# A change to a kernel

A Trainium2 kernel in raw Bass. Each change is traced through the code before it is run; then its result is given, and at the end why.

## The inputs

From the reference program:

~~~python
kernel_name = 'mk_seq_preln_d1_jaxref_r8_ea6a46'
_drawn_inputs = setup_inputs
def setup_inputs(seed: int=0):
    np.random.seed(seed)
    _w = jnp.asarray
    def _L0_attn_setup():
        import jax, jax.numpy as jnp
        import numpy as np
        NQ, NKV, HD, SW = (32, 8, 64, 64)
        QM = NQ // NKV
        def _rope_tables(L):
            inv_freq = (1.0 / 1024.0) ** jnp.linspace(0.0, 1.0, HD // 4)
            inv_freq = jnp.concatenate([inv_freq, jnp.zeros(HD // 4)])
            theta = jnp.arange(L, dtype=jnp.float32)[:, None] * inv_freq[None, :]
            return (jnp.cos(theta), jnp.sin(theta))
        def _apply_rope(x, cos, sin):
            x1, x2 = jnp.split(x, 2, axis=-1)
            return jnp.concatenate([x1 * cos + x2 * sin, -x1 * sin + x2 * cos], axis=-1)
        key = jax.random.key(seed)
        k1, k2, k3 = jax.random.split(key, 3)
        B, L, D = (1, 256, 256)
        x = jax.random.normal(k1, (B, L, D), jnp.float32)
        W_qkv = jax.random.normal(k2, (D, (NQ + 2 * NKV) * HD), jnp.float32) * 0.02
        W_out = jax.random.normal(k3, (NQ * HD, D), jnp.float32) * 0.02
        s = jnp.zeros((1, NKV, QM), jnp.float32)
        return {'x': x, 'W_qkv': W_qkv, 'W_out': W_out, 's': s}
    _L0_attn_in = _L0_attn_setup()
    def _L0_ffn_setup():
        import math
        import jax, jax.numpy as jnp
        import numpy as np
        NUM_EXPERTS = 8
        TOP_K = 2
        CAP_FACTOR = 1.25
        D_MODEL = 256
        D_HIDDEN = 1024
        B, S = (4, 256)
        key = jax.random.key(seed)
        ks = jax.random.split(key, 6)
        x = jax.random.normal(ks[0], (B, S, D_MODEL), dtype=jnp.float32)
        gating_w = jax.random.normal(ks[1], (D_MODEL, NUM_EXPERTS), dtype=jnp.float32) * (1.0 / math.sqrt(D_MODEL))
        w1 = jax.random.normal(ks[2], (NUM_EXPERTS, D_MODEL, D_HIDDEN), dtype=jnp.float32) * (1.0 / math.sqrt(D_MODEL))
        b1 = jnp.zeros((NUM_EXPERTS, D_HIDDEN), dtype=jnp.float32)
        w2 = jax.random.normal(ks[3], (NUM_EXPERTS, D_HIDDEN, D_MODEL), dtype=jnp.float32) * (1.0 / math.sqrt(D_HIDDEN))
        b2 = jnp.zeros((NUM_EXPERTS, D_MODEL), dtype=jnp.float32)
        return {'x': x, 'gating_w': gating_w, 'w1': w1, 'b1': b1, 'w2': w2, 'b2': b2}
    _L0_ffn_in = _L0_ffn_setup()
    _d = {'L0_attn_x': _L0_attn_in['x'], 'L0_attn_W_qkv': _L0_attn_in['W_qkv'], 'L0_attn_W_out': _L0_attn_in['W_out'], 'L0_attn_s': _L0_attn_in['s'], 'L0_ffn_gating_w': _L0_ffn_in['gating_w'], 'L0_ffn_w1': _L0_ffn_in['w1'], 'L0_ffn_b1': _L0_ffn_in['b1'], 'L0_ffn_w2': _L0_ffn_in['w2'], 'L0_ffn_b2': _L0_ffn_in['b2']}
    _x0 = _d['L0_attn_x']
    _d['L0_attn_x'] = jax.random.normal(jax.random.fold_in(jax.random.key(seed), 1), (4, 512, 256), dtype=_x0.dtype)
    del _x0
    return _d
def setup_inputs(seed=0):
    import zlib
    import numpy as np
    out = dict(_drawn_inputs(seed))
    spreads = {'L0_attn_s': (0.0, 0.1), 'L0_ffn_b1': (0.0, 0.1), 'L0_ffn_b2': (0.0, 0.1)}
    factors = {}
    for name, (base, spread) in spreads.items():
        noise = np.random.default_rng([zlib.crc32(name.encode()), seed]).standard_normal(out[name].shape)
        drawn = base * np.exp(spread * noise) if base else spread * noise
        out[name] = jnp.asarray(drawn.astype(out[name].dtype))
    for name, factor in factors.items():
        out[name] = (out[name] * factor).astype(out[name].dtype)
    return out
~~~

## The kernel

This version passes the check below. Parts that the changes do not touch are left out, as marked.

~~~python
from contextlib import ExitStack
import concourse.bass as bass
from concourse import mybir
from concourse.alu_op_type import AluOpType as ALU
F32 = mybir.dt.float32
F32R = mybir.dt.float32r
U32 = mybir.dt.uint32
ACT = mybir.ActivationFunctionType
AX = mybir.AxisListType.X
P = 128
B, L, D = 4, 512, 256
T = B * L
TILES = T // P
TPB = L // P
KC = D // P
NKV, QM, HD = 8, 4, 64
NQ = NKV * QM
GROUPS = B * NKV
BAND = 64
GW = QM * HD + 2 * HD
RH = HD // 4
PAIRS = QM // 2
UNITS = QM * TPB
E, HID, CAP, TOPK = 8, 1024, 640, 2
HC = HID // P
SLOTT = CAP // P
HALF = CAP // 2
EPS = 1e-5
SCALE = HD ** -0.5
MASKED = -3.0e38
NOWHERE = 1.0e6
LAG = 4
RING = 8
def moe_layer(nc, x, w_qkv, w_out, sink, gate_w, w1, b1, w2, b2, rope, out):
# ... lines 35 to 58 stand in the diff
        before = sb("before", [P, P])
        ones = sb("ones", [P, P])
        iota8 = sb("iota8", [P, E])
# ... lines 62 to 71 left out
        placed = sb("placed", [P, E])
# ... lines 73 to 81 left out
        s_const = sem("s_const")
        s_x_in = [sem(f"s_x_in{b}") for b in range(B)]
        s_w0_in = sem("s_w0_in")
        s_wo_in = sem("s_wo_in")
        s_sink_in = sem("s_sink_in")
        s_weights_in = sem("s_weights_in")
# ... lines 88 to 95 left out
        s_ln = sem("s_ln")
        s_sink = sem("s_sink")
        s_denom = sem("s_denom")
        s_place = sem("s_place")
# ... lines 100 to 102 left out
        s_passed = sem("s_passed")
        s_var = sem("s_var")
# ... lines 105 to 112 stand in the diff
        s_split = sem("s_split")
        s_qk_turned = sem("s_qk_turned")
# ... lines 115 to 125 left out
        s_recip_sb = sem("s_recip_sb")
        s_pv = sem("s_pv")
        s_heads = sem("s_heads")
        s_y = sem("s_y")
        s_residual = sem("s_residual")
        s_zero_rows = sem("s_zero_rows")
# ... lines 132 to 156 left out
        s_hidden_lo = sem("s_hidden_lo")
        s_expert = sem("s_expert")
        s_expert_sb = sem("s_expert_sb")
        s_expert_out = sem("s_expert_out")
        s_gathered = [sem("s_gathered0"), sem("s_gathered1")]
# ... lines 162 to 174 stand in the diff
        sink_cur = sb("sink_cur", [P, 2, QM], c=actx)
        sink_neg = sb("sink_neg", [P, 2, QM], c=actx)
        qk_sb = [sb(f"qk_sb{i}", [P, GW - HD], c=actx) for i in range(2)]
        v_next = sb("v_next", [P, TPB, HD], c=actx)
        rot_a = sb("rot_a", [P, (QM + 1) * 2 * RH], c=actx)
        rot_b = sb("rot_b", [P, (QM + 1) * 2 * RH], c=actx)
        qk_split = [sb(f"qk_split{i}", [P, 6 * P], F32R, c=actx) for i in range(2)]
# ... lines 182 to 188 stand in the diff
        sink_arg = sb("sink_arg", [P, UNITS], c=actx)
        sink_exp = sb("sink_exp", [P, UNITS], c=actx)
# ... lines 191 to 198 stand in the diff
        w2_raw = sb("w2_raw", [P, HC, D], c=mctx)
        b1_rows = sb("b1_rows", [E * HC, P], c=mctx)
        b1_sb = sb("b1_sb", [P, E, HC], c=mctx)
# ... lines 202 to 222 left out
        def start_ahead(eng, name):
            for s in AHEAD[name]:
                eng.sem_inc(s, 1)
        def later(n):
            return not isinstance(n, int) or n > 0
        def plain(eng):
# ... lines 229 to 242 stand in the diff
                    step(n, g, j, int(nxt), b)
                if prev:
# ... lines 245 to 250 left out
        def all_periods(eng, step, route):
# ... lines 252 to 261 left out
            with eng.Fori(0, NKV // 2 - 2) as i:
                for k in range(2):
                    period(step, i * 2 + (GROUPS - NKV + 2 + k), k)
            period(step, GROUPS - 2, 0)
            period(step, GROUPS - 1, 1, nxt=False)
# ... lines 267 to 304 stand in the diff
            sp.wait_ge(s_residual, 2 * GROUPS + 1)
            sp.dma_start(b1_rows[:, :], b1.rearrange("e (c p) -> (e c) p", p=P)).then_inc(s_bias_in, 16)
# ... lines 307 to 309 left out
            sp.wait_ge(s_scattered, 16 * TILES * TOPK)
            def slots_in(e):
                sp.dma_start(slots[:, :, :], slot_rows[bass.ds(e * CAP, CAP), :]
                             .rearrange("(p j) d -> p j d", j=SLOTT)).then_inc(s_slots_in, 16)
# ... lines 314 to 339 left out
        def _(pool):
            start_ahead(pool, "pool")
            steps = [0]
            def own(ins):
                steps[0] += 1
                ins.then_inc(s_pool, 1)
                pool.wait_ge(s_pool, steps[0])
            own(nc.gpsimd.memset(identity[:, :], 0.0))
            nc.gpsimd.affine_select(out=identity[:, :], in_=identity[:, :], compare_op=ALU.not_equal, fill=1.0,
# ... lines 349 to 364 stand in the diff
                q = g * TPB + t
                pool.wait_ge(s_proj_out, q + 1)
                if later(q - 1):
                    pool.wait_ge(s_qk_turned, q - 1)
                src, dst = qk_sb[t % 2], qk_split[t % 2]
# ... lines 370 to 376 left out
                base = before_group + q * ROT_STEPS
# ... lines 378 to 402 left out
            def group(g, j, routed=None):
                for t in range(TPB):
                    split(g, t)
                    if routed is not None:
                        scatter(routed, t)
                keep_v(g, j)
            def scatter(b, t):
# ... lines 410 to 412 left out
                for k in range(TOPK):
                    c = t * TOPK + k
                    nc.gpsimd.indirect_dma_start(
                        slot_rows, bass.IndirectOffsetOnAxis(ap=scatter_idx[:, c:c + 1], axis=0),
                        xn2[:, t, :], None, bounds_check=E * CAP - 1, oob_is_err=False).then_inc(s_scattered, 16)
# ... lines 418 to 423 left out
            nc.gpsimd.affine_select(out=before[:, :], in_=before[:, :], compare_op=ALU.is_gt, fill=0.0, base=0,
# ... lines 425 to 436 stand in the diff
            with pool.Fori(0, NKV // 2 - 2) as i:
# ... lines 438 to 441 left out
            with pool.Fori(0, E) as e:
                pool.wait_ge(s_w1_hi, e + 1)
                nc.gpsimd.tensor_tensor(w1_lo[:, :, :], w1_raw[:, :, :], w1_hi[:, :, :].bitcast(F32),
                                        ALU.subtract).then_inc(s_w1_lo, 1)
                pool.wait_ge(s_w2_hi, e + 1)
                nc.gpsimd.tensor_tensor(w2_lo[:, :, :], w2_raw[:, :, :], w2_hi[:, :, :].bitcast(F32),
                                        ALU.subtract).then_inc(s_w2_lo, 1)
            pool.wait_ge(s_expert_out, 16 * E)
            for b in range(B):
                if later(b - 1):
                    pool.wait_ge(s_combined, b - 1)
                for c in range(TPB * TOPK):
                    n = b * TPB * TOPK + c
                    nc.gpsimd.indirect_dma_start(
                        gathered[b % 2][:, c, :], None, expert_rows,
# ... lines 457 to 471 stand in the diff
                if later(q - 1):
                    act.wait_ge(s_split, q - 1)
                if t == 0 and later(g):
                    act.wait_ge(s_v, g)
                nc.scalar.activation(qk_sb[t % 2][:, :], PROJ[:, 0:GW - HD], ACT.Copy)
                nc.scalar.activation(v_next[:, t, :], PROJ[:, GW - HD:GW], ACT.Copy).then_inc(s_proj_out, 1)
            def k_out(g, j, t):
                act.wait_ge(s_qk_turned, g * TPB + t + 1)
                nc.scalar.activation(k_st[j][:, :, t * P:(t + 1) * P],
                                     KTURN[:, 0:2 * P].rearrange("p (s q) -> p s q", s=2),
                                     ACT.Copy).then_inc(s_k_ready, 1)
            def act_step(n, g, j, follow, routed):
# ... lines 484 to 486 left out
                    k_out(g, j, QK_AT[n])
# ... lines 488 to 496 stand in the diff
                                         bias=neg_max[j][:, n:n + 1], scale=-1.0,
                                         accum_out=sums[j][:, n:n + 1]).then_inc(s_probs, 1)
                u = n - LAG
                if 0 <= u < UNITS and u % 2 == 1:
# ... lines 501 to 504 left out
                    nc.scalar.activation(probs_t[h][:, :, t * P:(t + 1) * P],
                                         TURN[1][:, :].rearrange("p (c q) -> p c q", c=TPB),
                                         ACT.Copy).then_inc(s_probs_t[1], 1)
                if n in SINK_AT:
                    p = SINK_AT[n]
# ... lines 510 to 531 stand in the diff
                    nc.scalar.activation(x2T[:, half * 4:half * 4 + 4, :],
                                         KTURN[:, :].rearrange("p (c q) -> p c q", c=4),
                                         ACT.Copy).then_inc(s_x2T, 1)
# ... lines 535 to 563 left out
            def relus(e, with_w2):
                act.wait_ge(s_b1, e + 2)
                for c in range(HC):
# ... lines 567 to 570 left out
                    for half in range(2):
                        ins = nc.scalar.activation(hidden[c % 2][:, half * HALF:(half + 1) * HALF],
# ... lines 573 to 584 left out
                relus(e, True)
# ... lines 586 to 620 stand in the diff
                                      QTURN[:, :].rearrange("p (h q) -> p h q", h=QM)).then_inc(s_q_ready, 1)
            def sinks(g, j):
                cols = sink_all[:, bass.ds((g % NKV) * QM, QM)]
                nc.vector.tensor_copy(sink_cur[:, j, :], cols).then_inc(s_sink, 1)
                nc.vector.tensor_scalar(sink_neg[:, j, :], cols, -1.0, None, ALU.mult).then_inc(s_sink, 1)
            def dve_step(n, g, j, follow, routed):
                if n == -1:
                    sinks(g, j)
                if 0 <= n < UNITS:
# ... lines 630 to 634 left out
                    if later(U - RING + 1):
# ... lines 636 to 642 stand in the diff
                    h, t = divmod(u, TPB)
# ... lines 644 to 657 left out
                if n in RECIP_AT:
# ... lines 659 to 664 left out
                    nc.vector.reciprocal(recip[:, 8 * p:8 * p + 8], denom[:, 8 * p:8 * p + 8]).then_inc(s_denom, 1)
# ... lines 666 to 668 left out
                    nc.vector.tensor_copy(recip_cols[:, :, :, :],
                                          recip[:, 8 * p:8 * p + 8].rearrange("p (h t) -> p t h", t=TPB)
                                          .unsqueeze(3).broadcast_to([P, TPB, 2, HD])).then_inc(s_recip, 1)
                if n in HEADS_AT:
                    p = HEADS_AT[n]
                    dve.wait_ge(s_pv, 2 * g + p + 1 + 1)
# ... lines 675 to 681 stand in the diff
                    if later(2 * g):
                        dve.wait_ge(s_residual, 2 * g + 1)
                    rows = x_sb[:, bass.ds((g // NKV) * TPB + 2 * half, 2), :]
                    nc.vector.tensor_tensor(rows, rows, PROJ[:, :].rearrange("p (t d) -> p t d", t=2),
# ... lines 686 to 708 stand in the diff
                    plain(dve)
                    ln(nc.vector.bn_stats(stats[:, t, :], x_sb[:, bass.ds(b * TPB + t, 1), :]
                                          .rearrange("p a d -> p (a d)")), 2 * t + 1)
# ... lines 712 to 727 stand in the diff
                        nc.vector.tensor_scalar(xn2[:, t, :],
                                                x_sb[:, bass.ds(b * TPB + t, 1), :].rearrange("p a d -> p (a d)"),
                                                mean_var[:, t, 0:1], rstd[:, t:t + 1],
                                                ALU.subtract, ALU.mult).then_inc(s_norm2, 1)
# ... lines 732 to 830 left out
            for b in range(B):
# ... lines 832 to 835 left out
                for t in range(TPB):
                    n = b * TPB + t
                    nc.vector.scalar_tensor_tensor(combined[i][:, t, :], gathered[i][:, 2 * t, :],
                                                   item_w[:, 2 * n:2 * n + 1], x_sb[:, n, :],
                                                   ALU.mult, ALU.add).then_inc(s_first, 1)
                dve.wait_ge(s_first, TPB * (b + 1))
                for t in range(TPB):
                    n = b * TPB + t
                    ins = nc.vector.scalar_tensor_tensor(combined[i][:, t, :], gathered[i][:, 2 * t + 1, :],
                                                         item_w[:, 2 * n + 1:2 * n + 2], combined[i][:, t, :],
                                                         ALU.mult, ALU.add)
                ins.then_inc(s_combined, 1)
        @block.tensor
# ... lines 849 to 870 stand in the diff
                    pe.wait_ge(s_proj_out, q)
# ... lines 872 to 880 stand in the diff
                pe.wait_ge(s_split, q + 1)
                if later(q):
                    pe.wait_ge(s_q_ready, q)
                    pe.wait_ge(s_k_ready, q)
                if t == 0 and later(2 * g - 2):
                    pe.wait_ge(s_recip_sb, 2 * g - 2)
                if t == 3 and later(2 * g - 1):
                    pe.wait_ge(s_recip_sb, 2 * g - 1)
                if t == 0 and routed is not None:
                    pe.wait_ge(s_x2T, routed * 2 + 2)
                src = qk_split[t % 2]
# ... lines 892 to 894 left out
                for s in range(2):
                    ins = nc.tensor.transpose(KTURN[:, s * P:(s + 1) * P].bitcast(F32R),
                                              src[:, (QM + s) * P:(QM + s + 1) * P], identity_r[:, :])
                ins.then_inc(s_qk_turned, 1)
            def pe_step(n, g, j, follow, routed):
# ... lines 900 to 934 left out
                if n in PV_AT:
# ... lines 936 to 944 left out
                    for hh in range(2):
                        ins = nc.tensor.matmul(OUT[hh * HD:(hh + 1) * HD, :], v_sb[j][:, c, :],
# ... lines 947 to 949 left out
                if n in Y_AT:
# ... lines 951 to 956 left out
                    for tt in range(2):
                        t = 2 * half + tt
                        for p in range(PAIRS):
                            ins = nc.tensor.matmul(
                                PROJ[:, tt * D:(tt + 1) * D], heads[p][:, t * P:(t + 1) * P],
                                wo_sb[:, bass.ds((g % NKV) * PAIRS + p, 1), :].rearrange("p a n -> p (a n)"),
                                start=(p == 0), stop=(p == PAIRS - 1))
# ... lines 964 to 983 stand in the diff
            def pe_route(r, b, last):
                if r in (3, 4):
# ... lines 986 to 989 left out
                    elif not last:
                        pe.wait_ge(s_k_ready, b * (NKV * TPB) + (NKV + 2) * TPB)
                    for m in range(2 * KC):
                        t, kc = 2 * half + m // KC, m % KC
                        ins = nc.tensor.transpose(KTURN[:, m * P:(m + 1) * P], xn2[:, t, kc * P:(kc + 1) * P],
                                                  identity[:, :])
                    ins.then_inc(s_norm2_turned, 1)
                if r == 6:
# ... lines 998 to 1000 left out
                    for t in range(TPB):
                        for kc in range(KC):
                            ins = nc.tensor.matmul(PROJ[:, t * E:(t + 1) * E], x2T[:, t * KC + kc, :],
# ... lines 1004 to 1023 left out
            def turn_slots(e):
# ... lines 1025 to 1028 left out
                for m in range(KC * SLOTT):
                    kc, s = divmod(m, SLOTT)
                    ins = nc.tensor.transpose(banks[m // 4][:, (m % 4) * P:(m % 4 + 1) * P],
                                              slots[:, s, kc * P:(kc + 1) * P], identity[:, :])
                    if m % 4 == 3 or m == KC * SLOTT - 1:
                        ins.then_inc(s_slots_turned, 1)
            W1X = [(w1_hi, slots_hi), (w1_hi, slots_lo), (w1_lo, slots_hi)]
            W2X = [(hidden_hi, w2_hi), (hidden_hi, w2_lo), (hidden_lo, w2_hi)]
            def to_hidden(e):
                pe.wait_ge(s_slots_lo, e * 3 + 3)
                pe.wait_ge(s_w1_lo, e + 1)
# ... lines 1040 to 1046 stand in the diff
                        for kc in range(KC):
                            for m, (w, a) in enumerate(W1X):
                                at = kc * CAP + half * HALF
                                ins = nc.tensor.matmul(banks[4 + 2 * (c % 2) + half][:, 0:HALF],
                                                       w[:, kc, c * P:(c + 1) * P], a[:, at:at + HALF],
                                                       start=(kc == 0 and m == 0), stop=(kc == KC - 1 and m == 2))
# ... lines 1053 to 1063 stand in the diff
                    ins.then_inc(s_expert, 1)
            turn_slots(0)
# ... lines 1066 to 1099 left out
~~~

## The check

Each version is built for the chip and then run in the instruction-level simulator with its race detector on. The run must end, and the outputs must be finite and agree with the reference within bounds. A version can fail by a data race, a semaphore race, a deadlock, NaN or inf, wrong values, a read of memory that it has not written, or a refusal by the build. The simulator fills memory that was never written with NaN and refuses most reads of bytes that still belong to an earlier tile.

## Change 1, to the kernel above

~~~diff
--- before.py
+++ after.py
@@ -35,24 +35,26 @@
     ctx = ExitStack()
     with ctx:
         slot_rows = nc.dram_tensor("slot_rows", (E * CAP, D), F32, kind="Internal").ap()
+        x_parts = nc.dram_tensor("x_parts", (B, P, 2 * KC * L), F32, kind="Internal").ap()
         expert_rows = nc.dram_tensor("expert_rows", (E * CAP, D), F32, kind="Internal").ap()
         def sem(name):
             return ctx.enter_context(nc.semaphore(name))
         def sb(name, shape, dt=F32, c=ctx):
             return c.enter_context(nc.sbuf_tensor(name, shape, dt))
         banks = [ctx.enter_context(nc.psum_tensor(f"bank{i}", [P, 512], F32)) for i in range(8)]
-        FFN2 = banks[4:8] + banks[3:4]
+        FFN2 = banks[3:8]
         SCORE, TURN = banks[0:2], banks[2:4]
         OUT, PROJ, QTURN, KTURN = banks[4], banks[5], banks[6], banks[7]
+        LN_TILES = TILES - TPB
         x_sb = sb("x_sb", [P, TILES, D])
         identity = sb("identity", [P, P])
-        stats = sb("stats", [P, TPB, 6])
-        mean_var = sb("mean_var", [P, TPB, 2])
-        var_eps = sb("var_eps", [P, TPB])
-        std = sb("std", [P, TPB])
-        rstd0 = sb("rstd0", [P, TPB])
-        newton = sb("newton", [P, TPB])
-        rstd = sb("rstd", [P, TPB])
+        stats = sb("stats", [P, LN_TILES, 6])
+        mean_var = sb("mean_var", [P, LN_TILES, 2])
+        var_eps = sb("var_eps", [P, LN_TILES])
+        std = sb("std", [P, LN_TILES])
+        rstd0 = sb("rstd0", [P, LN_TILES])
+        newton = sb("newton", [P, LN_TILES])
+        rstd = sb("rstd", [P, LN_TILES])
         gate_sb = sb("gate_sb", [P, KC, E])
         xn2 = sb("xn2", [P, TPB, D])
         x2T = sb("x2T", [P, TPB * KC, P])
@@ -105,8 +107,13 @@
         s_std = sem("s_std")
         s_norm = sem("s_norm")
         s_norm_turned = sem("s_norm_turned")
-        s_xT = sem("s_xT")
+        s_xT_hi = sem("s_xT_hi")
+        s_xT_lo = sem("s_xT_lo")
+        s_parts_out = sem("s_parts_out")
+        s_wq_hi = sem("s_wq_hi")
+        s_wq_lo = sem("s_wq_lo")
         s_xcur = sem("s_xcur")
+        s_batch = sem("s_batch")
         s_proj = sem("s_proj")
         s_proj_out = sem("s_proj_out")
         s_v = sem("s_v")
@@ -162,13 +169,12 @@
         s_combined = sem("s_combined")
         s_out = [sem("s_out0"), sem("s_out1")]
         actx = ExitStack()
-        xT = sb("xT", [P, KC, T - L], c=actx)
-        w_sb = sb("w_sb", [P, KC, NKV, GW], c=actx)
+        w_qkv_hi = sb("w_qkv_hi", [P, KC, NKV, GW], F32R, c=actx)
+        w_qkv_lo = sb("w_qkv_lo", [P, KC, NKV, GW], F32R, c=actx)
         wo_sb = sb("wo_sb", [P, NQ // 2, D], c=actx)
-        xcur = sb("xcur", [P, KC, L], c=actx)
-        xn = sb("xn", [P, 2, D], c=actx)
-        zeros = sb("zeros", [P, D], c=actx)
-        mask = sb("mask", [P, TPB, L], c=actx)
+        xcur = sb("xcur", [P, 2, KC, L], F32R, c=actx)
+        MASK_W = 2 * L - P
+        mask = sb("mask", [P, MASK_W], c=actx)
         rope_sb = sb("rope_sb", [P, TPB, 3, RH], c=actx)
         identity_r = sb("identity_r", [P, P], F32R, c=actx)
         sink_all = sb("sink_all", [P, NQ], c=actx)
@@ -182,7 +188,8 @@
         q_st = [sb(f"q_st{i}", [P, QM, L], F32R, c=actx) for i in range(2)]
         k_st = [sb(f"k_st{i}", [P, 2, L], F32R, c=actx) for i in range(2)]
         v_sb = [sb(f"v_sb{i}", [P, TPB, HD], c=actx) for i in range(2)]
-        probs = [sb(f"probs{i}", [P, L], c=actx) for i in range(RING)]
+        probs_ring = sb("probs_ring", [P, RING, L], c=actx)
+        probs = [probs_ring[:, i, :] for i in range(RING)]
         probs_t = [sb(f"probs_t{h}", [P, TPB, L], c=actx) for h in range(QM)]
         neg_max = [sb(f"neg_max{i}", [P, UNITS], c=actx) for i in range(2)]
         sums = [sb(f"sums{i}", [P, UNITS], c=actx) for i in range(2)]
@@ -191,8 +198,9 @@
         denom = sb("denom", [P, UNITS], c=actx)
         recip = sb("recip", [P, UNITS], c=actx)
         recip_cols = sb("recip_cols", [P, TPB, 2, HD], c=actx)
-        recip_sb = [sb(f"recip_sb{p}", [P, L], c=actx) for p in range(PAIRS)]
-        heads = [sb(f"heads{p}", [P, L], c=actx) for p in range(PAIRS)]
+        recip_sb = sb("recip_sb", [P, L], c=actx)
+        heads_sb = sb("heads_sb", [P, PAIRS, L], c=actx)
+        heads = [heads_sb[:, p, :] for p in range(PAIRS)]
         actx.close()
         mctx = ExitStack()
         w1_raw = sb("w1_raw", [P, KC, HID], c=mctx)
@@ -229,14 +237,14 @@
             eng.sem_inc(s_passed, 1)
         x_rows = x.rearrange("b (t p) d -> p (b t) d", p=P)
         out_rows = out.rearrange("b (t p) d -> p (b t) d", p=P)
-        PROJ_AT = {-15: 0, -13: 1, -12: 2, -7: 3}
+        PROJ_AT = {-15: 0, -13: 1, -11: 2, -7: 3}
         QK_AT = {-11: 0, -8: 1, -5: 2, -2: 3}
-        PV_AT = {13 + 8 * p + c: (p, c) for p in range(PAIRS) for c in range(TPB)}
+        PV_AT = {13 + 9 * p + c: (p, c) for p in range(PAIRS) for c in range(TPB)}
         SINK_AT = {8: 0, 16: 1}
         RECIP_AT = {10: 0, 17: 1}
         WIDEN_AT = {13: 0, 19: 1}
-        HEADS_AT = {17: 0, 25: 1}
-        Y_AT = {26: 0, 28: 1}
+        HEADS_AT = {17: 0, 26: 1}
+        Y_AT = {27: 0, 29: 1}
         def period(step, g, j, prev=True, cur=True, nxt=True, also=None, b=None):
             for n in range(UNITS):
                 if cur:
@@ -267,38 +275,54 @@
             period(step, GROUPS, 0, cur=False, nxt=False, also=route_first(B - 1))
             for r in range(UNITS):
                 route(r, B - 1, True)
+        def xT_part(n, part):
+            b, t = divmod(n, TPB)
+            if b == 0:
+                return xcur[:, part, :, t * P:(t + 1) * P]
+            return probs_t[b][:, part * KC:(part + 1) * KC, t * P:(t + 1) * P].bitcast(F32R)
+        NORM_BANKS = banks[0:4]
+        WQ_RAW = [(first, buf.rearrange("p h q -> p (h q)")[:, 0:KC * n * GW]
+                   .rearrange("p (c s n) -> p c s n", c=KC, n=GW), n)
+                  for first, buf, n in [(0, heads_sb[:, :, :], 1), (1, probs_ring[:, :, :], 5), (6, probs_t[0][:, :, :], 2)]]
+        def wq_raw(a, b):
+            for first, view, n in WQ_RAW:
+                if first <= a and b <= first + n:
+                    return view[:, :, a - first:b - first, :]
         block = ctx.enter_context(nc.Block())
         @block.sync
         def _(sp):
             sp.dma_start(x_sb[:, 0:TPB, :], x_rows[:, 0:TPB, :]).then_inc(s_x_in[0], 16)
             QW, KW = NQ * HD, NKV * HD
             parts = [(0, QM * HD, 0), (QM * HD, HD, QW), (QM * HD + HD, HD, QW + KW)]
-            for at, width, col in parts:
-                sp.dma_start(w_sb[:, :, 0, at:at + width],
-                             w_qkv[:, col:col + width].rearrange("(c p) n -> p c n", p=P)).then_inc(s_w0_in, 16)
+            def load_wq(first, n, done):
+                for kc in range(KC):
+                    rows = w_qkv[kc * P:(kc + 1) * P, :]
+                    for at, width, col in parts:
+                        a = col + first * width
+                        sp.dma_start(wq_raw(first, first + n)[:, kc, :, at:at + width],
+                                     rows[:, a:a + n * width].rearrange("p (g n) -> p g n", n=width)).then_inc(done, 16)
+            load_wq(0, 1, s_w0_in)
             sp.dma_start(rope_sb[:, :, :, :], rope).then_inc(s_small_in, 16)
-            sp.wait_ge(s_w0_in, 16 * 3)
+            sp.wait_ge(s_w0_in, 16 * 3 * KC)
             for b in range(1, B):
                 sp.dma_start(x_sb[:, b * TPB:(b + 1) * TPB, :],
                              x_rows[:, b * TPB:(b + 1) * TPB, :]).then_inc(s_x_in[b], 16)
-            for kc in range(KC):
-                rows = w_qkv[kc * P:(kc + 1) * P, :]
-                for at, width, col in parts:
-                    sp.dma_start(w_sb[:, kc, 1:NKV, at:at + width],
-                                 rows[:, col + width:col + NKV * width].rearrange("p (g n) -> p g n", n=width)
-                                 ).then_inc(s_weights_in, 16)
+            load_wq(1, 5, s_weights_in)
+            load_wq(6, 2, s_weights_in)
             sp.dma_start(sink_all[:, :], sink.rearrange("a k m -> a (k m)").partition_broadcast(P)
                          .rearrange("p a n -> p (a n)")).then_inc(s_sink_in, 16)
             sp.dma_start(wo_sb[:, :, :], w_out.rearrange("(c p) n -> p c n", p=P)).then_inc(s_wo_in, 16)
             sp.dma_start(gate_sb[:, :, :], gate_w.rearrange("(c p) e -> p c e", p=P)).then_inc(s_gate_in, 16)
             sp.wait_ge(s_const, 3)
             sp.dma_start(slot_rows.rearrange("(p j) d -> p j d", p=P),
-                         zeros[:, :].unsqueeze(1).broadcast_to([P, E * CAP // P, D])).then_inc(s_zero_rows, 16)
-            sp.wait_ge(s_xT, TILES)
-            with sp.Fori(1, B) as b:
-                sp.wait_ge(s_proj, b * (NKV * TPB))
-                sp.dma_start(xcur[:, :, :], xT[:, :, bass.ds(b * L - L, L)]).then_inc(s_xcur, 16)
-            sp.wait_ge(s_xcur, 16 * (B - 1))
+                         x2T[:, 0:KC, :].rearrange("p c d -> p (c d)").unsqueeze(1)
+                         .broadcast_to([P, E * CAP // P, D])).then_inc(s_zero_rows, 16)
+            sp.wait_ge(s_xT_lo, TPB)
+            sp.sem_inc(s_batch, 1)
+            for b in range(1, B):
+                sp.wait_ge(s_xT_hi, (b + 1) * TPB)
+                sp.wait_ge(s_xT_lo, (b + 1) * TPB)
+                sp.dma_start(x_parts[b], probs_t[b][:, :, :].rearrange("p c q -> p (c q)")).then_inc(s_parts_out, 16)
             sp.wait_ge(s_proj, GROUPS * TPB)
             sp.dma_start(w1_raw[:, :, :], w1[0].rearrange("(c p) n -> p c n", p=P)).then_inc(s_w1_in, 16)
             sp.dma_start(w2_raw[:, :, :], w2[0].rearrange("(c p) n -> p c n", p=P)).then_inc(s_w2_in, 16)
@@ -349,16 +373,13 @@
                                     base=0, pattern=[[-1, P]], channel_multiplier=1).then_inc(s_const, 1)
             pool.wait_ge(s_const, 1)
             nc.gpsimd.tensor_copy(identity_r[:, :], identity[:, :]).then_inc(s_const, 1)
-            nc.gpsimd.memset(zeros[:, :], 0.0)
-            own(nc.gpsimd.memset(mask[:, :, :], MASKED))
-            for t in range(TPB):
-                own(nc.gpsimd.affine_select(out=mask[:, t, :], in_=mask[:, t, :], compare_op=ALU.is_ge, fill=0.0,
-                                            base=t * P, pattern=[[-1, L]], channel_multiplier=1))
-                last = nc.gpsimd.affine_select(out=mask[:, t, :], in_=mask[:, t, :], compare_op=ALU.is_ge, fill=0.0,
-                                               base=BAND - 1 - t * P, pattern=[[1, L]], channel_multiplier=-1)
-                if t < TPB - 1:
-                    own(last)
-            last.then_inc(s_const, 1)
+            nc.gpsimd.memset(x2T[:, 0:KC, :], 0.0)
+            own(nc.gpsimd.memset(mask[:, :], MASKED))
+            own(nc.gpsimd.affine_select(out=mask[:, :], in_=mask[:, :], compare_op=ALU.is_ge, fill=0.0,
+                                        base=L - P, pattern=[[-1, MASK_W]], channel_multiplier=1))
+            nc.gpsimd.affine_select(out=mask[:, :], in_=mask[:, :], compare_op=ALU.is_ge, fill=0.0,
+                                    base=BAND - 1 - (L - P), pattern=[[1, MASK_W]],
+                                    channel_multiplier=-1).then_inc(s_const, 1)
             before_group = steps[0]
             ROT_STEPS = 4
             def split(g, t):
@@ -425,12 +446,20 @@
                                     pattern=[[1, P]], channel_multiplier=-1).then_inc(s_const, 1)
             for g in range(1, 4):
                 group(g, g % 2)
+            pool.wait_ge(s_parts_out, 16 * (B - 1))
             pool.wait_ge(s_zero_rows, 16)
             with pool.Fori(0, B - 1) as b:
-                with pool.Fori(0, NKV // 2 - 1) as i:
+                with pool.Fori(0, NKV // 2 - 2) as i:
                     for j in range(2):
                         group(b * NKV + i * 2 + (j + 4), j)
-                group(b * NKV + (NKV + 2), 0)
+                pool.wait_ge(s_proj, b * (NKV * TPB) + NKV * TPB)
+                plain(pool)
+                nc.gpsimd.dma_start(xcur[:, :, :, :].rearrange("p a c q -> p (a c q)"),
+                                    x_parts[bass.ds(b + 1, 1)].rearrange("a p n -> p (a n)")).then_inc(s_xcur, 16)
+                pool.wait_ge(s_xcur, b * 16 + 16)
+                pool.sem_inc(s_batch, 1)
+                for j in range(3):
+                    group(b * NKV + (NKV + j), j % 2)
                 group(b * NKV + (NKV + 3), 1, routed=b)
                 pool.wait_ge(s_scattered, b * (16 * TPB * TOPK) + 16 * TPB * TOPK)
                 pool.sem_inc(s_rows_gone, 1)
@@ -457,15 +486,16 @@
                         bass.IndirectOffsetOnAxis(ap=gather_idx[:, n:n + 1], axis=0)).then_inc(s_gathered[b % 2], 16)
         @block.scalar
         def _(act):
-            def norm_out(b):
-                act.wait_ge(s_var, b + 1)
-                nc.scalar.activation(std[:, :], var_eps[:, :], ACT.Sqrt).then_inc(s_std, 1)
-                for t in range(TPB):
-                    act.wait_ge(s_norm_turned, b * TPB + t + 1)
-                    rows = xcur[:, :, t * P:(t + 1) * P] if b == 0 else xT[:, :, (b - 1) * L + t * P:(b - 1) * L + (t + 1) * P]
-                    nc.scalar.activation(rows,
-                                         SCORE[t % 2][:, 0:D].rearrange("p (c q) -> p c q", c=KC),
-                                         ACT.Copy).then_inc(s_xT, 1)
+            def root(n):
+                act.wait_ge(s_var, n + 1)
+                nc.scalar.activation(std[:, 0:(TPB, LN_TILES)[n]], var_eps[:, 0:(TPB, LN_TILES)[n]],
+                                     ACT.Sqrt).then_inc(s_std, 1)
+            def norm_hi(n):
+                act.wait_ge(s_norm_turned, n + 1)
+                nc.scalar.activation(xT_part(n, 0), NORM_BANKS[n % 4][:, 0:D].rearrange("p (c q) -> p c q", c=KC),
+                                     ACT.Copy).then_inc(s_xT_hi, 1)
+            def wq_hi(a, b):
+                nc.scalar.activation(w_qkv_hi[:, :, a:b, :], wq_raw(a, b), ACT.Copy).then_inc(s_wq_hi, 1)
             def proj_out(g, t):
                 q = g * TPB + t
                 act.wait_ge(s_proj, q + 1)
@@ -488,9 +518,9 @@
                 if n - 1 in WIDEN_AT:
                     p = WIDEN_AT[n - 1]
                     act.wait_ge(s_recip_wide, 2 * g + p + 1)
-                    if later(2 * g + p - 1):
-                        act.wait_ge(s_heads, 2 * g + p - 1 + 1)
-                    nc.scalar.activation(recip_sb[p][:, :], QTURN[:, :], ACT.Copy).then_inc(s_recip_sb, 1)
+                    if later(2 * g + p):
+                        act.wait_ge(s_heads, 2 * g + p + 1)
+                    nc.scalar.activation(recip_sb[:, :], QTURN[:, :], ACT.Copy).then_inc(s_recip_sb, 1)
                 if 0 <= n < UNITS:
                     act.wait_ge(s_neg_max, g * UNITS + n + 1)
                     nc.scalar.activation(probs[n % RING][:, :], probs[n % RING][:, :], ACT.Exp,
@@ -510,22 +540,37 @@
                     act.wait_ge(s_sink_arg, 2 * g + p + 1)
                     nc.scalar.activation(sink_exp[:, 8 * p:8 * p + 8], sink_arg[:, 8 * p:8 * p + 8],
                                          ACT.Exp).then_inc(s_sink_exp, 1)
-            norm_out(0)
-            proj_out(0, 0)
-            proj_out(0, 1)
-            norm_out(1)
+            act.wait_ge(s_w0_in, 16 * 3 * KC)
+            wq_hi(0, 1)
+            root(0)
+            for n in range(TPB):
+                norm_hi(n)
+            for t in range(2):
+                proj_out(0, t)
+            act.wait_ge(s_weights_in, 16 * 6 * KC)
+            wq_hi(1, 2)
+            root(1)
+            wq_hi(2, 6)
             proj_out(0, 2)
+            for n in range(TPB, 2 * TPB):
+                norm_hi(n)
             k_out(0, 0, 0)
-            norm_out(2)
+            for n in range(2 * TPB, 3 * TPB):
+                norm_hi(n)
             proj_out(0, 3)
             k_out(0, 0, 1)
-            norm_out(3)
+            for n in range(3 * TPB, 4 * TPB):
+                norm_hi(n)
+            wq_hi(6, 8)
             k_out(0, 0, 2)
             k_out(0, 0, 3)
+            act.wait_ge(s_parts_out, 16 * (B - 1))
             def act_route(r, b, last):
                 if r == 0:
-                    act.wait_ge(s_var, b + (B + 1))
-                    nc.scalar.activation(std[:, :], var_eps[:, :], ACT.Sqrt).then_inc(s_std, 1)
+                    act.wait_ge(s_var, b + 3)
+                    nc.scalar.activation(std[:, 0:TPB], var_eps[:, 0:TPB], ACT.Sqrt).then_inc(s_std, 1)
+                if r == 3:
+                    act.wait_ge(s_zero_rows, 16)
                 if r in (3, 4):
                     half = r - 3
                     act.wait_ge(s_norm2_turned, b * 2 + half + 1)
@@ -586,35 +631,41 @@
         @block.vector
         def _(dve):
             start_ahead(dve, "dve")
-            def layernorm_stats(src, n):
-                k = n * 13
-                for t in range(TPB):
-                    nc.vector.bn_stats(stats[:, t, :], src(t)).then_inc(s_ln, 1)
-                    dve.wait_ge(s_ln, k + 2 * t + 1)
-                    plain(dve)
+            LN_STEPS = [0, 2 * TPB + 5, 2 * TPB + 5 + 2 * LN_TILES + 5]
+            def layernorm(n, first, tiles):
+                k = LN_STEPS[n] + 2 * tiles
+                for t in range(tiles):
+                    if t % TPB == 0:
+                        dve.wait_ge(s_x_in[(first + t) // TPB], 16)
+                    nc.vector.bn_stats(stats[:, t, :], x_sb[:, first + t, :]).then_inc(s_ln, 1)
+                    dve.wait_ge(s_ln, LN_STEPS[n] + 2 * t + 1)
                     nc.vector.bn_aggr(mean_var[:, t, :], stats[:, t, :]).then_inc(s_ln, 1)
-                dve.wait_ge(s_ln, k + 8)
-                nc.vector.tensor_scalar(var_eps[:, :], mean_var[:, :, 1], EPS, None, ALU.add).then_inc(s_var, 1)
+                dve.wait_ge(s_ln, k)
+                nc.vector.tensor_scalar(var_eps[:, 0:tiles], mean_var[:, 0:tiles, 1], EPS, None, ALU.add).then_inc(s_var, 1)
                 dve.wait_ge(s_std, n + 1)
-                nc.vector.reciprocal(rstd0[:, :], std[:, :]).then_inc(s_ln, 1)
-                dve.wait_ge(s_ln, k + 9)
-                nc.vector.tensor_tensor(newton[:, :], rstd0[:, :], rstd0[:, :], ALU.mult).then_inc(s_ln, 1)
-                dve.wait_ge(s_ln, k + 10)
-                nc.vector.tensor_tensor(newton[:, :], newton[:, :], var_eps[:, :], ALU.mult).then_inc(s_ln, 1)
-                dve.wait_ge(s_ln, k + 11)
-                nc.vector.tensor_scalar(newton[:, :], newton[:, :], -0.5, 1.5, ALU.mult, ALU.add).then_inc(s_ln, 1)
-                dve.wait_ge(s_ln, k + 12)
-                nc.vector.tensor_tensor(rstd[:, :], rstd0[:, :], newton[:, :], ALU.mult).then_inc(s_ln, 1)
-                dve.wait_ge(s_ln, k + 13)
-            nc.vector.memset(placed[:, :], 0.0).then_inc(s_place, 1)
-            def norm(b):
-                dve.wait_ge(s_x_in[b], 16)
-                layernorm_stats(lambda t: x_sb[:, b * TPB + t, :], b)
-                for t in range(TPB):
-                    if later(b * TPB + t - 1):
-                        dve.wait_ge(s_norm_turned, b * TPB + t - 1)
-                    nc.vector.tensor_scalar(xn[:, t % 2, :], x_sb[:, b * TPB + t, :], mean_var[:, t, 0:1],
-                                            rstd[:, t:t + 1], ALU.subtract, ALU.mult).then_inc(s_norm, 1)
+                nc.vector.reciprocal(rstd0[:, 0:tiles], std[:, 0:tiles]).then_inc(s_ln, 1)
+                dve.wait_ge(s_ln, k + 1)
+                nc.vector.tensor_tensor(newton[:, 0:tiles], rstd0[:, 0:tiles], rstd0[:, 0:tiles], ALU.mult).then_inc(s_ln, 1)
+                dve.wait_ge(s_ln, k + 2)
+                nc.vector.tensor_tensor(newton[:, 0:tiles], newton[:, 0:tiles], var_eps[:, 0:tiles], ALU.mult).then_inc(s_ln, 1)
+                dve.wait_ge(s_ln, k + 3)
+                nc.vector.tensor_scalar(newton[:, 0:tiles], newton[:, 0:tiles], -0.5, 1.5, ALU.mult, ALU.add).then_inc(s_ln, 1)
+                dve.wait_ge(s_ln, k + 4)
+                nc.vector.tensor_tensor(rstd[:, 0:tiles], rstd0[:, 0:tiles], newton[:, 0:tiles], ALU.mult).then_inc(s_ln, 1)
+                dve.wait_ge(s_ln, k + 5)
+            def normalise(n, t):
+                if n >= TPB:
+                    dve.wait_ge(s_norm_turned, n - TPB + 1)
+                nc.vector.tensor_scalar(xn2[:, n % TPB, :], x_sb[:, n, :], mean_var[:, t, 0:1],
+                                        rstd[:, t:t + 1], ALU.subtract, ALU.mult).then_inc(s_norm, 1)
+            def norm_lo(n):
+                dve.wait_ge(s_xT_hi, n + 1)
+                nc.vector.tensor_tensor(xT_part(n, 1), NORM_BANKS[n % 4][:, 0:D].rearrange("p (c q) -> p c q", c=KC),
+                                        xT_part(n, 0).bitcast(F32), ALU.subtract).then_inc(s_xT_lo, 1)
+            def wq_lo(a, b, n):
+                dve.wait_ge(s_wq_hi, n)
+                nc.vector.tensor_tensor(w_qkv_lo[:, :, a:b, :], wq_raw(a, b), w_qkv_hi[:, :, a:b, :].bitcast(F32),
+                                        ALU.subtract).then_inc(s_wq_lo, 1)
             def q_out(g, j, t):
                 dve.wait_ge(s_qk_turned, g * TPB + t + 1)
                 nc.vector.tensor_copy(q_st[j][:, :, t * P:(t + 1) * P],
@@ -636,7 +687,7 @@
                         dve.wait_ge(s_turned, U - RING + 1)
                     plain(dve)
                     nc.vector.tensor_tensor_reduce(
-                        probs[n % RING][:, :], SCORE[n % 2][:, :], mask[:, t, :], -SCALE, sink_neg[:, j, h:h + 1],
+                        probs[n % RING][:, :], SCORE[n % 2][:, :], mask[:, L - P - t * P:2 * L - P - t * P], -SCALE, sink_neg[:, j, h:h + 1],
                         ALU.add, ALU.min, neg_max[j][:, n:n + 1]).then_inc(s_neg_max, 1)
                 u = n - LAG
                 if 0 <= u < UNITS and u % 2 == 0:
@@ -675,7 +726,7 @@
                     dve.wait_ge(s_recip_sb, 2 * g + p + 1)
                     if later(2 * g):
                         dve.wait_ge(s_y, 2 * g + 1)
-                    nc.vector.tensor_tensor(heads[p][:, :], OUT[:, :], recip_sb[p][:, :], ALU.mult).then_inc(s_heads, 1)
+                    nc.vector.tensor_tensor(heads[p][:, :], OUT[:, :], recip_sb[:, :], ALU.mult).then_inc(s_heads, 1)
                 if n - 1 in Y_AT:
                     half = Y_AT[n - 1]
                     dve.wait_ge(s_y, 2 * g + half + 1 + 1)
@@ -686,23 +737,34 @@
                                             ALU.add).then_inc(s_residual, 1)
                 if n in QK_AT:
                     q_out(g, j, QK_AT[n])
-            norm(0)
-            norm(1)
-            q_out(0, 0, 0)
-            norm(2)
-            q_out(0, 0, 1)
-            norm(3)
-            q_out(0, 0, 2)
+            layernorm(0, 0, TPB)
+            for n in range(TPB):
+                normalise(n, n)
+            wq_lo(0, 1, 1)
+            for n in range(TPB):
+                norm_lo(n)
+            layernorm(1, TPB, LN_TILES)
+            for b in range(1, B):
+                for n in range(b * TPB, b * TPB + TPB):
+                    normalise(n, n - TPB)
+                if b == 1:
+                    wq_lo(1, 2, 2)
+                for n in range(b * TPB, b * TPB + TPB):
+                    norm_lo(n)
+                q_out(0, 0, b - 1)
+            wq_lo(2, 6, 3)
             q_out(0, 0, 3)
             dve.wait_ge(s_sink_in, 16)
             sinks(0, 0)
+            wq_lo(6, 8, 4)
+            dve.wait_ge(s_parts_out, 16 * (B - 1))
             def dve_route(r, b, last):
                 def step(ins, n):
                     ins.then_inc(s_route, 1)
                     dve.wait_ge(s_route, b * 12 + n)
                 def ln(ins, n):
                     ins.then_inc(s_ln, 1)
-                    dve.wait_ge(s_ln, (b + B) * 13 + n)
+                    dve.wait_ge(s_ln, b * 13 + (LN_STEPS[2] + n))
                 if r < 0:
                     t = r - ROUTE_FROM
                     dve.wait_ge(s_residual, b * (2 * NKV) + (2 * NKV + t // 2))
@@ -712,16 +774,16 @@
                     plain(dve)
                     nc.vector.bn_aggr(mean_var[:, t, :], stats[:, t, :]).then_inc(s_ln, 1)
                 if r == 0:
-                    dve.wait_ge(s_ln, (b + B) * 13 + 8)
-                    nc.vector.tensor_scalar(var_eps[:, :], mean_var[:, :, 1], EPS, None, ALU.add).then_inc(s_var, 1)
+                    dve.wait_ge(s_ln, b * 13 + (LN_STEPS[2] + 8))
+                    nc.vector.tensor_scalar(var_eps[:, 0:TPB], mean_var[:, 0:TPB, 1], EPS, None, ALU.add).then_inc(s_var, 1)
                 if r == 1:
-                    dve.wait_ge(s_std, b + (B + 1))
-                    ln(nc.vector.reciprocal(rstd0[:, :], std[:, :]), 9)
-                    ln(nc.vector.tensor_tensor(newton[:, :], rstd0[:, :], rstd0[:, :], ALU.mult), 10)
-                    ln(nc.vector.tensor_tensor(newton[:, :], newton[:, :], var_eps[:, :], ALU.mult), 11)
+                    dve.wait_ge(s_std, b + 3)
+                    ln(nc.vector.reciprocal(rstd0[:, 0:TPB], std[:, 0:TPB]), 9)
+                    ln(nc.vector.tensor_tensor(newton[:, 0:TPB], rstd0[:, 0:TPB], rstd0[:, 0:TPB], ALU.mult), 10)
+                    ln(nc.vector.tensor_tensor(newton[:, 0:TPB], newton[:, 0:TPB], var_eps[:, 0:TPB], ALU.mult), 11)
                 if r == 2:
-                    ln(nc.vector.tensor_scalar(newton[:, :], newton[:, :], -0.5, 1.5, ALU.mult, ALU.add), 12)
-                    ln(nc.vector.tensor_tensor(rstd[:, :], rstd0[:, :], newton[:, :], ALU.mult), 13)
+                    ln(nc.vector.tensor_scalar(newton[:, 0:TPB], newton[:, 0:TPB], -0.5, 1.5, ALU.mult, ALU.add), 12)
+                    ln(nc.vector.tensor_tensor(rstd[:, 0:TPB], rstd0[:, 0:TPB], newton[:, 0:TPB], ALU.mult), 13)
                     dve.wait_ge(s_rows_gone, b + 1)
                 if r in (2, 3):
                     for t in (2 * r - 4, 2 * r - 3):
@@ -849,22 +911,18 @@
         def _(pe):
             start_ahead(pe, "pe")
             pe.wait_ge(s_const, 2)
-            def turn_norm(b):
-                for t in range(TPB):
-                    n = b * TPB + t
-                    pe.wait_ge(s_norm, n + 1)
-                    if n >= 2:
-                        pe.wait_ge(s_xT, n - 1)
-                    for kc in range(KC):
-                        ins = nc.tensor.transpose(SCORE[t % 2][:, kc * P:(kc + 1) * P],
-                                                  xn[:, t % 2, kc * P:(kc + 1) * P], identity[:, :])
-                    ins.then_inc(s_norm_turned, 1)
+            def turn_norm(n):
+                pe.wait_ge(s_norm, n + 1)
+                if n >= 4:
+                    pe.wait_ge(s_xT_lo, n - 3)
+                for kc in range(KC):
+                    ins = nc.tensor.transpose(NORM_BANKS[n % 4][:, kc * P:(kc + 1) * P],
+                                              xn2[:, n % TPB, kc * P:(kc + 1) * P], identity[:, :])
+                ins.then_inc(s_norm_turned, 1)
             def project(g, t, routed=None):
                 q = g * TPB + t
                 if t == 0:
-                    pe.wait_ge(s_xT, TPB)
-                    if later(g - 1):
-                        pe.wait_ge(s_xcur, (g // NKV) * 16)
+                    pe.wait_ge(s_batch, (g // NKV) + 1)
                     if later(2 * g - 4):
                         pe.wait_ge(s_residual, 2 * g - 4 + 1)
                 if later(q):
@@ -872,9 +930,10 @@
                 if t == 3 and routed is not None:
                     pe.wait_ge(s_shifted, routed + 1)
                 for kc in range(KC):
-                    ins = nc.tensor.matmul(PROJ[:, 0:GW], xcur[:, kc, t * P:(t + 1) * P],
-                                           w_sb[:, kc, bass.ds(g % NKV, 1), :].rearrange("p a n -> p (a n)"),
-                                           start=(kc == 0), stop=(kc == KC - 1))
+                    for m, (part, w) in enumerate([(0, w_qkv_hi), (0, w_qkv_lo), (1, w_qkv_hi)]):
+                        ins = nc.tensor.matmul(PROJ[:, 0:GW], xcur[:, part, kc, t * P:(t + 1) * P],
+                                               w[:, kc, bass.ds(g % NKV, 1), :].rearrange("p a n -> p (a n)"),
+                                               start=(kc == 0 and m == 0), stop=(kc == KC - 1 and m == 2))
                 ins.then_inc(s_proj, 1)
             def turn_qk(g, t, routed=None):
                 q = g * TPB + t
@@ -964,20 +1023,24 @@
                     ins.then_inc(s_y, 1)
                 if n in QK_AT:
                     turn_qk(g, QK_AT[n], routed)
-            turn_norm(0)
-            pe.wait_ge(s_w0_in, 16 * 3)
-            project(0, 0)
-            project(0, 1)
-            turn_norm(1)
+            for n in range(TPB):
+                turn_norm(n)
+            pe.wait_ge(s_wq_lo, 1)
+            for t in range(2):
+                project(0, t)
             project(0, 2)
+            for n in range(TPB, 2 * TPB):
+                turn_norm(n)
             turn_qk(0, 0)
-            turn_norm(2)
+            for n in range(2 * TPB, 3 * TPB):
+                turn_norm(n)
             project(0, 3)
             turn_qk(0, 1)
-            turn_norm(3)
+            for n in range(3 * TPB, 4 * TPB):
+                turn_norm(n)
             turn_qk(0, 2)
             turn_qk(0, 3)
-            pe.wait_ge(s_weights_in, 16 * 3 * KC)
+            pe.wait_ge(s_wq_lo, 4)
             pe.wait_ge(s_wo_in, 16)
             pe.wait_ge(s_gate_in, 16)
             pe.wait_ge(s_const, 4)
@@ -1040,7 +1103,7 @@
                 for c in range(HC):
                     n = e * HC + c
                     if c < 2 and later(e):
-                        pe.wait_ge(s_expert_sb, e * SLOTT - (3 if c == 0 else 1))
+                        pe.wait_ge(s_expert_sb, e * SLOTT - (2 if c == 0 else 0))
                     if later(n - 1):
                         pe.wait_ge(s_relu, n - 1)
                     for half in range(2):
@@ -1053,11 +1116,10 @@
                     ins.then_inc(s_hidden, 1)
             def to_rows(e):
                 pe.wait_ge(s_w2_lo, e + 1)
-                pe.wait_ge(s_hidden_lo, e * HC + HC)
-                if later(e):
-                    pe.wait_ge(s_expert_sb, e * SLOTT)
                 for s in range(SLOTT):
                     for c in range(HC):
+                        if s == 0:
+                            pe.wait_ge(s_hidden_lo, e * HC + (c + 1))
                         for m, (a, w) in enumerate(W2X):
                             ins = nc.tensor.matmul(FFN2[s][:, 0:D], a[:, c, s * P:(s + 1) * P], w[:, c, :],
                                                    start=(c == 0 and m == 0), stop=(c == HC - 1 and m == 2))
~~~

### Trace

1. The hunks, in order.
   - Setup: adds DRAM `x_parts`, makes `FFN2` `banks[3:8]`, and widens the statistics tiles to `LN_TILES`=12.
   - Semaphores: `s_xT` is replaced by `s_xT_hi/lo`, and `s_parts_out`, `s_wq_hi/lo` and `s_batch` are added.
   - SBUF: `w_qkv_hi/lo` and a two-part `xcur` in F32R; `xT`, `xn` and `zeros` go; the mask is one 896-wide strip; `probs_ring`, one `recip_sb`, `heads_sb`.
   - Schedule: `PROJ_AT`, `PV_AT`, `HEADS_AT` and `Y_AT` shift by one.
   - SP: raw weights staged in `heads_sb`, `probs_ring` and `probs_t[0]`; x parts go to DRAM.
   - Pool: zeros come from `x2T`, the mask is new, and `xcur` is reloaded per batch.
   - ACT: `root`, `norm_hi`, `wq_hi`; new waits for the shared `recip_sb`.
   - DVE: `layernorm`, `normalise`, `norm_lo`, `wq_lo`; the block at 586-620 is rewritten, with new `s_ln` bases.
   - PE: four norm banks and three-term projections.
   - MoE: `to_hidden` waits e*5-2 / e*5, and `to_rows` waits per chunk.

2. MoE banks. `FFN2[s]` is now bank 3+s. `to_hidden` writes banks 4,5 for c=0 and 6,7 for c=1. Banks 4,5 held s=1,2 of expert e-1, evacuated at count (e-1)*5+3 = e*5-2; banks 6,7 need e*5. Both constants match. `to_rows` at s=0 touches bank 3 only, and by s=1 all eight `s_hidden_lo` waits have passed. `turn_slots` has m up to 9, so it uses banks 0-2. Clean.

3. Raw weight views. Group 0 needs 768 of 1024 floats in `heads_sb`, five groups need 3840 of 4096 in `probs_ring`, and two need 1536 of 2048 in `probs_t[0]`. `wq_raw(2,6)` falls in the second view, since 6 <= 1+5. `load_wq(0,1)` makes 6 DMAs, 96, matching `16 * 3 * KC`. The other loads make 12 DMAs, 192, matching `16 * 6 * KC`. These are full totals, as the DMA page of the Trainium skill requires.

4. x parts. `probs_t[b]` holds chunks (part, kc) by 512, 2048 floats, the layout of `xcur` flattened. SP stores after `s_xT_hi` and `s_xT_lo` reach (b+1)*4. ACT and DVE wait `s_parts_out` 48 before the attention periods reuse `probs_t`; Pool waits 48 before reading DRAM. The Pool load goes from F32 to F32R, a cast that the DMA page of the Trainium skill allows only from GpSimd, which is the issuer. Legal.

5. Can the `xcur` overwrite race with projections? For b=0 Pool waits `s_proj` 32, so batch 0 is fully projected, then `s_xcur` 16, then increments `s_batch`. PE waits `s_batch` g//8+1, so 2 at g=8. SP's increment is the first, and Pool's first one follows 32 projections that themselves needed it. The last trip, b=2, waits 96 and 48. Pool groups are 4..7, then 8,9,10 on buffers 0,1,0, then 11 on 1; none is dropped. No race.

6. Norm banks. PE writes bank n%4 after `s_xT_lo >= n-3`, so n=4 waits for `norm_lo(0)`; ACT reads after the turn and DVE after `s_xT_hi >= n+1`. The engines never share a bank at once. `xn2[n%4]` is rewritten after `s_norm_turned >= n-3`.

7. Startup cycle check. ACT does `norm_hi` 0-3, `proj_out` 0,1, `root(1)`, `proj_out` 2, `norm_hi` 4-7. DVE does `norm_lo` 0-3, then `layernorm(1)`, which supplies `s_var` 2. PE does turns 0-3, projects 0-2, turns 4-7, `turn_qk(0,0)`. `turn_qk(0,0)` needs `s_split` 1, which needs `s_proj_out` 1, already given. At the tail `turn_qk(0,3)` needs `s_q_ready` 3 and `s_k_ready` 3, which `q_out(0,0,2)` and `k_out(0,0,2)` supply. `wq_hi(6,8)` stands before `k_out(0,0,2)`, so `s_wq_lo` reaches 4. No cycle.

8. Layernorm counters. `LN_STEPS` is 0, 13, 42: 8+5, then 24+5. Route b starts at b*13+42 and ends 13 later. `s_var` and `s_std` are 2 after startup and b+3 in route b. They agree.

9. `recip_sb` as one buffer. The previous user of it for (g,p) is heads number 2g+p-1, complete at count 2g+p, plus one given ahead. The wait `2 * g + p + 1` is that, if `s_heads` starts one ahead (the table is left out, but the old formula has the same offset). DVE heads at 17 precede ACT's copy at 20.

10. Mask. The column is q+384-128t; the first select gives 128t+p-q and the second 63-128t+q-p, the old expressions. Slices run 384..896 for t=0 and 0..512 for t=3, inside 896.

11. Zero source. `x2T[:, 0:KC, :]` is 256 floats per partition, written before `s_const` 3. ACT waits `s_zero_rows` 16 at r==3 before overwriting it.

12. Removed lines of the DVE hunk. Between `layernorm_stats` and `norm` stood `nc.vector.memset(placed[:, :], 0.0).then_inc(s_place, 1)`. Does an added line restore it? The additions there are `LN_STEPS`, `layernorm`, `normalise`, `norm_lo` and `wq_lo`; the startup calls begin with `layernorm(0, 0, TPB)`. The Pool additions memset only `x2T` and `mask`. No added line names `placed` or `s_place`, so both the zeroing and one increment are lost.

13. What depends on it? `placed` is [P, E], by its name the number of tokens already placed per expert, carried across batches. Its users are in left-out lines (732-830 of DVE or 1004-1023 of PE), and no hunk alters them. The old memset carried an increment of `s_place`, a semaphore kept beside the DVE self-ordering ones `s_ln`, `s_sink` and `s_denom`. The likely use is a wait of b+1 before reading `placed` in route b, with an increment when the batch updates it. At b=0 that wait asks for 1 while the count is 0, and the increment that could raise it comes after the wait. DVE then stops in the first route, no destinations are made, and Pool and PE follow. If no wait counted the memset, the first read of `placed` would meet never-written bytes instead.

14. Schedule shift. Y moves to 27 and 29, and its residual additions to 28 and 30, positions 12 and 14 of the next period. Route steps wait on `s_residual` by t//2; `ROUTE_FROM` and the place of `also` are left out, so nothing is concluded. PV for p=1 starts at 22, after heads at 17.

15. Weighing. Weight staging, bank rotation, batch reload and MoE waits all hold. The lost initialisation of `placed` together with its `s_place` increment is certain in the text and independent of the schedule. Of its two effects, the missing increment blocks first wherever a wait guards the read, so a hang in the first routing is forecast; a read of unwritten memory is the alternative.

Verdict before the run: it deadlocks (chance of passing: 4 in 100).

### Result

The version deadlocked.

~~~text
DeadlockException: Deadlock detected!
simulate(): machine quiescent with 16 timeline(s) still parked — deadlock:
  Core 0: DVE waits for an instruction of its own.
  The program has branches, so an instruction said to be still to come may never run.
  Core 0: DVE is stuck at I-4455 (TensorTensor, kernel.py:835): s_place (Sem120) is 0 and must be >= 1. DVE I-4459 (TensorTensor, kernel.py:837) would add 1, but comes 2 instructions after this wait, on the same engine; 1 more instruction would add to it.
  Core 0: SP is stuck at I-93 (DMACopy, kernel.py:327): s_proj (Sem136) is 44 and must be >= 128. PE I-6306 (Matmult, kernel.py:934) adds 1 on each pass of its loop, and PE is stuck in that loop at I-7769; 27 more instructions would add to it.
  Core 0: ACT is stuck at I-2322 (Activation, kernel.py:526): s_neg_max (Sem144) is 157 and must be >= 158. DVE I-10220 (ISA, kernel.py:689) adds 1 on each pass of its loop, and DVE is stuck in that loop at I-4455; 127 more instructions wou
~~~

## Trying a fix

Step 12 found the fault: the DVE hunk drops the memset of `placed` with its increment of `s_place`. The message agrees: DVE is stuck at I-4455 with `s_place` 0, needing 1, and I-4459, two instructions later, would add 1. The repair must restore zeroing and increment together.

~~~diff
--- before.py
+++ after.py
@@ -738,4 +738,5 @@
                 if n in QK_AT:
                     q_out(g, j, QK_AT[n])
+            nc.vector.memset(placed[:, :], 0.0).then_inc(s_place, 1)
             layernorm(0, 0, TPB)
             for n in range(TPB):
~~~

The memset runs once on DVE, before every route, so `s_place` is 1 when the first routing wait asks for 1, and `placed` holds zeros. `placed` belongs to the outer stack, so no attention or MoE buffer shares its bytes, and no space is added. The remaining risk is a fault that the deadlock hid, for example in routing, the reload of `xcur` for a later batch, the reuse of `recip_sb`, or the shifted schedule. The trace found those sound where printed. Chance of passing: 84 in 100.

The patched version passed the check.

The pass confirms that the lost line was what stopped the run, and that no second fault shows in this check (the patched version was not run on a chip). The patch cures it: the added line restores both effects and gives up nothing of the change. No single hunk is proven by the pass. The forecast says of routing and the shifted schedule "The trace found those sound where printed"; step 14 left the route's placement open, "so nothing is concluded".

## Why change 1 failed

DVE takes its stream in order, so it cannot pass a wait whose missing increment comes later in that stream. The rule comes from the code and the message, and the Trainium skill's page on debugging hangs lists an unsatisfiable wait as a usual cause. Before the change, the memset ran ahead of every route. Nothing here is specific to the simulator, so a chip would hang as well (not run).

The trace in hindsight. The verdict was right, and by the true cause. Step 12 decided it by listing the removed lines of the DVE hunk and finding no successor for the `placed` memset; step 13 gave the self-wait at count 0. Step 13 rested on left-out lines: the wait of b+1 and the increment behind it were guesses. The message confirms the first trip; the b+1 pattern for later batches stays unseen. Step 9's assumed head start on `s_heads` and step 14's open placement of the route are not contradicted by the patched version, which keeps those lines. The unzeroed `placed` was the same deletion's second effect; the patched version does not have it.

To carry over. When a refactor replaces a block of helper definitions, list every statement in the removed block, those between the helpers included, and for each write and each `.then_inc` among them find what still supplies the bytes and the counts that the remaining lines need.
